# Sharing the node one-hot construction for the picked chunks between VectorE and ScalarE

A Trainium2 kernel in raw Bass, reviewed for correctness before it was run.

## The reference

~~~python
import numpy as np
import jax
import jax.numpy as jnp
def _softmax(x, axis=-1):
    return jax.nn.softmax(x, axis=axis)
def _gelu(x):
    return jax.nn.gelu(x, approximate=True)
def _silu(x):
    return jax.nn.silu(x)
def _sigmoid(x):
    return jax.nn.sigmoid(x)
def _layernorm(x, axis=-1, eps=1e-05):
    m = jnp.mean(x, axis=axis, keepdims=True)
    v = jnp.var(x, axis=axis, keepdims=True)
    return (x - m) / jnp.sqrt(v + eps)
def _scatter_add(tgt, idx, src, axis=0):
    return tgt.at[idx].add(src)
def _segment_sum(src, seg, n):
    return jax.ops.segment_sum(src, seg, n)
kernel_name = 'mk_gnn_resnorm_d1_gnn_r8_aac23d'
def setup_inputs(seed: int=0):
    np.random.seed(seed)
    _w = jnp.asarray
    def _rec_inputs():
        import jax
        import jax.numpy as jnp
        _gk = jax.random.key(seed)
        x = -0.0005121 + 1.001 * jax.random.normal(jax.random.fold_in(_gk, 1), (6250, 64), jnp.float32)
        src = jax.random.randint(jax.random.fold_in(_gk, 2), (200000,), 0, 6250, jnp.int32)
        dst = jax.random.randint(jax.random.fold_in(_gk, 3), (200000,), 0, 6250, jnp.int32)
        _o = jnp.argsort(dst, stable=True)
        src = src[_o]
        dst = dst[_o]
        edge_attr_64 = 0.000135552 + 1.00015 * jax.random.normal(jax.random.fold_in(_gk, 11), (200000, 64), jnp.float32)
        edge_weight = jax.random.uniform(jax.random.fold_in(_gk, 13), (200000,), jnp.float32, 0.0, 0.999998)
        return (x, src, dst, edge_attr_64, edge_weight)
    x, src, dst, edge_attr_64, edge_weight = _rec_inputs()
    def _L0_gnn_setup():
        import jax, jax.numpy as jnp
        import numpy as np
        N = 6250
        E = 100000
        DIN = 64
        DOUT = 64
        K = 5
        def _mixed(x, weights, edge_weights, edge_attr, Wgcn, bgcn, Wsage_s, Wsage_n, bsage, gin_eps, Wgin, bgin, Wgc1, Wgc2, bgc, Wedge, bedge, src, dst):
            n = x.shape[0]
            seg = lambda v: jax.ops.segment_sum(v, dst, num_segments=n)
            xs = x[src]
            deg_w = jnp.maximum(seg(edge_weights), 1.0)
            deg_c = jnp.maximum(seg(jnp.ones_like(edge_weights)), 1.0)
            norm = edge_weights / jnp.sqrt(deg_w[src] * deg_w[dst])
            gcn = seg(norm[:, None] * xs) @ Wgcn + bgcn
            sage = x @ Wsage_s + seg(xs) / deg_c[:, None] @ Wsage_n + bsage
            agg_w = seg(edge_weights[:, None] * xs)
            gin = ((1.0 + gin_eps) * x + agg_w) @ Wgin + bgin
            gconv = x @ Wgc1 + agg_w @ Wgc2 + bgc
            eop = seg(edge_weights[:, None] * jax.nn.relu(xs + edge_attr)) @ Wedge + bedge
            ops = jnp.stack([gcn, sage, gin, gconv, eop])
            return jnp.einsum('k,knd->nd', weights, ops)
        key = jax.random.key(seed)
        ks = jax.random.split(key, 18)
        s = 1.0 / np.sqrt(DIN)
        f32 = jnp.float32
        return {'x': jax.random.normal(ks[0], (N, DIN), f32), 'weights': jax.random.uniform(ks[1], (K,), f32), 'edge_weights': jax.random.uniform(ks[2], (E,), f32), 'edge_attr': jax.random.normal(ks[3], (E, DIN), f32), 'Wgcn': jax.random.normal(ks[4], (DIN, DOUT), f32) * s, 'bgcn': jnp.zeros((DOUT,), f32), 'Wsage_s': jax.random.normal(ks[5], (DIN, DOUT), f32) * s, 'Wsage_n': jax.random.normal(ks[6], (DIN, DOUT), f32) * s, 'bsage': jnp.zeros((DOUT,), f32), 'gin_eps': jnp.zeros((), f32), 'Wgin': jax.random.normal(ks[7], (DIN, DOUT), f32) * s, 'bgin': jnp.zeros((DOUT,), f32), 'Wgc1': jax.random.normal(ks[8], (DIN, DOUT), f32) * s, 'Wgc2': jax.random.normal(ks[9], (DIN, DOUT), f32) * s, 'bgc': jnp.zeros((DOUT,), f32), 'Wedge': jax.random.normal(ks[10], (DIN, DOUT), f32) * s, 'bedge': jnp.zeros((DOUT,), f32), 'edge_index': jax.random.randint(ks[11], (2, E), 0, N), 'with_linear': 0}
    _L0_gnn_all = _L0_gnn_setup()
    _L0_gnn_in = {k: v for k, v in _L0_gnn_all.items() if k in ('weights', 'Wgcn', 'bgcn', 'Wsage_s', 'Wsage_n', 'bsage', 'gin_eps', 'Wgin', 'bgin', 'Wgc1', 'Wgc2', 'bgc', 'Wedge', 'bedge')}
    del _L0_gnn_all
    return {'x': x, 'src': src, 'dst': dst, 'edge_attr_64': edge_attr_64, 'edge_weight': edge_weight, 'L0_gnn_weights': _L0_gnn_in['weights'], 'L0_gnn_Wgcn': _L0_gnn_in['Wgcn'], 'L0_gnn_bgcn': _L0_gnn_in['bgcn'], 'L0_gnn_Wsage_s': _L0_gnn_in['Wsage_s'], 'L0_gnn_Wsage_n': _L0_gnn_in['Wsage_n'], 'L0_gnn_bsage': _L0_gnn_in['bsage'], 'L0_gnn_gin_eps': _L0_gnn_in['gin_eps'], 'L0_gnn_Wgin': _L0_gnn_in['Wgin'], 'L0_gnn_bgin': _L0_gnn_in['bgin'], 'L0_gnn_Wgc1': _L0_gnn_in['Wgc1'], 'L0_gnn_Wgc2': _L0_gnn_in['Wgc2'], 'L0_gnn_bgc': _L0_gnn_in['bgc'], 'L0_gnn_Wedge': _L0_gnn_in['Wedge'], 'L0_gnn_bedge': _L0_gnn_in['bedge']}
def reference(x, src, dst, edge_attr_64, edge_weight, L0_gnn_weights, L0_gnn_Wgcn, L0_gnn_bgcn, L0_gnn_Wsage_s, L0_gnn_Wsage_n, L0_gnn_bsage, L0_gnn_gin_eps, L0_gnn_Wgin, L0_gnn_bgin, L0_gnn_Wgc1, L0_gnn_Wgc2, L0_gnn_bgc, L0_gnn_Wedge, L0_gnn_bedge):
    import jax
    import jax.numpy as jnp
    def _L0_gnn_ref(x, weights, edge_weights, edge_attr, Wgcn, bgcn, Wsage_s, Wsage_n, bsage, gin_eps, Wgin, bgin, Wgc1, Wgc2, bgc, Wedge, bedge, edge_index, with_linear):
        import jax, jax.numpy as jnp
        import numpy as np
        N = 6250
        E = 100000
        DIN = 64
        DOUT = 64
        K = 5
        def _mixed(x, weights, edge_weights, edge_attr, Wgcn, bgcn, Wsage_s, Wsage_n, bsage, gin_eps, Wgin, bgin, Wgc1, Wgc2, bgc, Wedge, bedge, src, dst):
            n = x.shape[0]
            seg = lambda v: jax.ops.segment_sum(v, dst, num_segments=n)
            xs = x[src]
            deg_w = jnp.maximum(seg(edge_weights), 1.0)
            deg_c = jnp.maximum(seg(jnp.ones_like(edge_weights)), 1.0)
            norm = edge_weights / jnp.sqrt(deg_w[src] * deg_w[dst])
            gcn = seg(norm[:, None] * xs) @ Wgcn + bgcn
            sage = x @ Wsage_s + seg(xs) / deg_c[:, None] @ Wsage_n + bsage
            agg_w = seg(edge_weights[:, None] * xs)
            gin = ((1.0 + gin_eps) * x + agg_w) @ Wgin + bgin
            gconv = x @ Wgc1 + agg_w @ Wgc2 + bgc
            eop = seg(edge_weights[:, None] * jax.nn.relu(xs + edge_attr)) @ Wedge + bedge
            ops = jnp.stack([gcn, sage, gin, gconv, eop])
            return jnp.einsum('k,knd->nd', weights, ops)
        src, dst = (edge_index[0], edge_index[1])
        return _mixed(x, weights, edge_weights, edge_attr, Wgcn, bgcn, Wsage_s, Wsage_n, bsage, gin_eps, Wgin, bgin, Wgc1, Wgc2, bgc, Wedge, bedge, src, dst)
    edge_index = jnp.stack([src, dst])
    x = _layernorm(x + _L0_gnn_ref(x, L0_gnn_weights, edge_weight, edge_attr_64, L0_gnn_Wgcn, L0_gnn_bgcn, L0_gnn_Wsage_s, L0_gnn_Wsage_n, L0_gnn_bsage, L0_gnn_gin_eps, L0_gnn_Wgin, L0_gnn_bgin, L0_gnn_Wgc1, L0_gnn_Wgc2, L0_gnn_bgc, L0_gnn_Wedge, L0_gnn_bedge, edge_index, 0), axis=-1)
    return x
_drawn_inputs = setup_inputs
def setup_inputs(seed=0):
    import zlib
    import numpy as np
    out = dict(_drawn_inputs(seed))
    spreads = {'L0_gnn_bgcn': (0.0, 2.0),
     'L0_gnn_bsage': (0.0, 2.0),
     'L0_gnn_bgin': (0.0, 0.396),
     'L0_gnn_bgc': (0.0, 0.627),
     'L0_gnn_bedge': (0.0, 0.8)}
    factors = {'L0_gnn_Wgcn': 64.0, 'L0_gnn_Wsage_s': 8.0, 'L0_gnn_Wsage_n': 45.703}
    for name, (base, spread) in spreads.items():
        noise = np.random.default_rng([zlib.crc32(name.encode()), seed]).standard_normal(out[name].shape)
        drawn = base * np.exp(spread * noise) if base else spread * noise
        out[name] = jnp.asarray(drawn.astype(out[name].dtype))
    for name, factor in factors.items():
        out[name] = (out[name] * factor).astype(out[name].dtype)
    return out
~~~

## The kernel before

This version passed the check below.

Parts that the change does not touch are left out, as marked.

~~~python
from contextlib import ExitStack
import concourse.bass as bass
import numpy as np
from concourse import mybir
F32 = mybir.dt.float32
F32R = mybir.dt.float32r
BF16 = mybir.dt.bfloat16
F16 = mybir.dt.float16
I32 = mybir.dt.int32
U32 = mybir.dt.uint32
ALU = mybir.AluOpType
ACT = mybir.ActivationFunctionType
AX = mybir.AxisListType
P = 128
N, D = 6250, 64
E = 200000
TILES = 8
CHUNK = P * TILES
CHUNKS = -(-E // CHUNK)
LAST_START = E - CHUNK
LAST_OLD = (CHUNKS - 1) * CHUNK - LAST_START
UNROLL = 4
ACCS = 4
LAG = 4
STEPS = CHUNKS // UNROLL
EARLY = 16
PICKED = 32
HEAD = 3
PACED = 5
BASE = EARLY + PICKED
LATE = CHUNKS - BASE
LATE_STEPS = LATE // UNROLL
EARLY_STEPS = -(-EARLY // UNROLL)
WINDOW = 40
WINDOWS = -(-N // WINDOW)
NT = -(-N // P)
NPAD = P * NT
SUMS = NPAD + WINDOW
TROW = D + 4
BLOCK = D + TROW
PART = D + 2
TOP_BITS = -(1 << 12)
BITS = WINDOW.bit_length()
SHIFTED = NT + NT
PAD = 1 << (BITS - 1)
TURNS = 8
TURN = 4
FAR = 1.0e6
EPS = 1e-5
GROUP = 7
NODE_TILES = 4
NODE_GROUPS = -(-NT // NODE_TILES)
SPLIT = 7
SLOTS = 4
HALF = TILES // 2
UNITS = 2 * PICKED
TURN_CHUNKS = 2
TURN_STEPS = TURN_CHUNKS * SLOTS // UNROLL
ROUNDS = PICKED // TURN_CHUNKS
PLAIN = 1
ROUND = 1.5 * 2.0 ** 23
assert CHUNKS == STEPS * UNROLL and EARLY % UNROLL == 0 and SLOTS == HALF and ACCS == UNROLL == LAG and NT >= WINDOW and NT % GROUP == 0 and 2 * PAD > WINDOW
assert EARLY % 2 == 0 and TURN_CHUNKS == 2 and BASE <= P and NPAD // SPLIT < 2048
assert 2 * (EARLY - 1 - PACED) - 1 <= 2 * WINDOW // TURN
assert BASE % UNROLL == 0 and SPLIT * SPLIT == NT and LATE_STEPS == EARLY_STEPS + ROUNDS * TURN_STEPS + PLAIN and TURN_CHUNKS * SLOTS % UNROLL == 0 and TURNS == 2 * TURN and 2 * WINDOW % TURN == 0
def build(nc, x, src, dst, edge_attr, edge_weight, mix, Wgcn, bgcn, Wsage_s, Wsage_n, bsage,
          gin_eps, Wgin, bgin, Wgc1, Wgc2, bgc, Wedge, bedge, out):
    ctx = ExitStack()
    with ctx:
        def sb(name, shape, dt=F32):
            return ctx.enter_context(nc.sbuf_tensor(name, shape, dt))
        def pb(name, shape):
            return ctx.enter_context(nc.psum_tensor(name, shape, F32))
        def sem(name):
            return ctx.enter_context(nc.semaphore(name))
        table = nc.dram_tensor("node_table", [NPAD, TROW], F32, kind="Internal").ap()
        key_rows = nc.dram_tensor("key_rows", [PICKED * CHUNK], F16, kind="Internal").ap()
        degree_rows = nc.dram_tensor("degree_rows", [2, NPAD], F32, kind="Internal").ap()
        LOW, HIGH = P, CHUNKS - P
# ... lines 80 to 88 left out
        FEATS, HOTS = UNROLL * TILES * BLOCK, UNROLL * TILES * 3 * WINDOW
# ... lines 90 to 138 left out
        inv_root = root_part[:, 0:NT]
        inv_count = sb("inv_count", [P, NT])
        table_sb = sums[:, 1, 0:NT * TROW].rearrange("p (t d) -> p t d", d=TROW)
        table_hi, table_lo = (sb(name, [P, NT, PART], F32R) for name in ("table_hi", "table_lo"))
        top = ring[:, FEATS:FEATS + NT * PART].rearrange("p (t d) -> p t d", d=PART)
        assert NT * TROW <= SUMS and NT * PART <= HOTS
        early_at = -(-nc.sbuf_base // 32) * 32
        early_flat = sb("early_x", [P, EARLY * TILES * D])
        early_x = early_flat[:, :].rearrange("p (c j d) -> p c j d", c=EARLY, d=D)
        row_far = early_flat[:, EARLY * TILES * D - CHUNK:EARLY * TILES * D]
        assert EARLY * TILES * D - CHUNK >= HEAD * TILES * D
        ids = sb("ids", [P, SPLIT])
        e_digit, key_flat = (scratch[:, k * PICKED * TILES:(k + 1) * PICKED * TILES] for k in range(2))
        key_bias = sb("key_bias", [P, 3])
        digit_hot = sb("digit_hot", [P, PICKED * TILES, SPLIT], BF16)
        HOT = SPLIT * P
        at_hots = HEAD * TILES * D
        assert at_hots + HALF * HOT <= EARLY * TILES * D
        node_hot = nc.alloc_sbuf_tensor_at("node_hot", [P, HALF, SPLIT, P], F32R, offset=early_at + 4 * at_hots)
        root_src = sb("root_src", [P, TILES])
        low_src = sb("low_src", [P, TILES])
        sizes = (2 * TILES * D, TILES * D, TILES * 3 * WINDOW, CHUNK, TILES * NT)
        ends = np.cumsum(sizes).tolist()
        sizes_g = (2 * HALF * BLOCK, 2 * HALF * D, HALF * 3 * WINDOW, 2 * SPLIT * PART, CHUNK)
        early = sb("early", [P, max(ends[-1], sum(sizes_g), TURNS * CHUNK // 2)])
        feat_e, attr_e, hot_e, high_e, low_e = (early[:, b - n:b] for b, n in zip(ends, sizes))
# ... lines 165 to 170 left out
        attr_g = attr_g.rearrange("p (s j d) -> p s j d", s=2, d=D)
        hot_g = hot_g.rearrange("p (j k n) -> p j k n", j=HALF, k=3)
        key_all = key_all.bitcast(F16)
        keys_of = [key_all[:, k * CHUNK:(k + 1) * CHUNK].rearrange("p (j e) -> p j e", e=P) for k in range(TURN_CHUNKS)]
# ... lines 175 to 219 left out
        OUT_BANKS = 4
# ... lines 221 to 249 left out
        relu_ready = sem("relu_ready")
        chunk_product = sem("chunk_product")
        early_idx_loaded, early_gathered = sem("early_idx_loaded"), sem("early_gathered")
        src_all_loaded, attr_e_loaded = sem("src_all_loaded"), sem("attr_e_loaded")
        distance_ready, high_ready = sem("distance_ready"), sem("high_ready")
        roots_product, early_chain, early_copied = sem("roots_product"), sem("early_chain"), sem("early_copied")
        early_summed, early_hots_ready = sem("early_summed"), sem("early_hots_ready")
        early_relu_ready, early_product, early_added = sem("early_relu_ready"), sem("early_product"), sem("early_added")
        added = sem("added")
        key_ready, key_stored = sem("key_ready"), sem("key_stored")
        key_loaded = [sem(f"key_loaded{k}") for k in range(TURN_CHUNKS)]
        key_bias_set, key_row_step = sem("key_bias_set"), sem("key_row_step")
        node_hot_made, picked = sem("node_hot_made"), sem("picked")
        pick_taken, pick_summed = sem("pick_taken"), sem("pick_summed")
        attr_g_loaded = [sem(f"attr_g_loaded{half}") for half in range(2)]
        summed_g, relu_g, hots_g_ready = sem("summed_g"), sem("relu_g"), sem("hots_g_ready")
        product_g, added_g = sem("product_g"), sem("added_g")
        weights_mixed = sem("weights_mixed")
        out_product, straightened, scaled_down = sem("out_product"), sem("straightened"), sem("scaled_down")
        centred, squared, var_ready, root_ready = sem("centred"), sem("squared"), sem("var_ready"), sem("root_ready")
        out_ready, stored = sem("out_ready"), sem("stored")
        FLIPS = 3 * 2 * (TILES // 4)
        DST_FLIPS = FLIPS // 3
        GROUPS = NT // GROUP
        SIGNS = 2 * (WINDOW + 1)
        SIGN_TURNS, WEIGHT_TURNS = -(-SIGNS // TURN), 2 * WINDOW // TURN
# ... lines 276 to 301 left out
        ROWS_LOADED = 4 * 16
# ... lines 303 to 309 left out
        X_LOADED = 3 * 16
        @block.sync
        def _(sp):
# ... lines 313 to 317 left out
            for of, to in node_rows(x, table_sb[:, :, 0:D]):
                sp.dma_start(to, of).then_inc(x_loaded, 16)
            sp.wait_ge(key_row_step, 3)
            sp.dma_start(key_rows.rearrange("(c e) -> c e", e=CHUNK), key_row16[EARLY:BASE]).then_inc(key_stored, 16)
# ... lines 322 to 328 left out
            with sp.Fori(0, n_pass) as v:
# ... lines 330 to 349 left out
                with sp.Fori(0, EARLY_STEPS - 1) as i:
                    for u in range(UNROLL):
# ... lines 352 to 354 left out
                        if u == 0:
                            sp.wait_ge(product_g, v * UNITS + 2)
                        load_early(i * UNROLL + u)
                for u in range(UNROLL):
                    c = (EARLY_STEPS - 1) * UNROLL + u
                    if c < EARLY and u % 2 == 0:
                        load_sources(c)
                    if u % 2 == 0:
                        load_attributes(EARLY_STEPS - 1, u // 2)
                    if c < EARLY:
                        load_early(c)
                sp.wait_ge(key_stored, 16)
                def load_keys(c, k, begun):
                    if begun:
                        sp.wait_ge(node_hot_made, (v * PICKED + c - 1) * 4 + 1)
                    sp.dma_start(key_all[:, k * CHUNK:(k + 1) * CHUNK], key_rows[bass.ds(c * CHUNK, CHUNK)].rearrange(
                        "(a e) -> a e", a=1).to_broadcast([P, CHUNK])).then_inc(key_loaded[k], 16)
                def load_unit(c, half):
                    sp.wait_ge(relu_g, (v * PICKED + c) * 2 + half + 1)
                    sp.dma_start(attr_g[:, half].rearrange("p j d -> p (j d)"), edge_attr[bass.ds((c + EARLY) * CHUNK, CHUNK), :].rearrange(
                        "(p j) d -> p (j d)", p=P)[:, half * HALF * D:(half + 1) * HALF * D]).then_inc(attr_g_loaded[half], 16)
                def turn(s, begun=True):
                    for m in range(TURN_CHUNKS * SLOTS):
                        k, r = m // SLOTS, m % SLOTS
                        c = s * TURN_CHUNKS + k
                        if m % 2:
                            load_attributes(EARLY_STEPS + s * TURN_STEPS + m // UNROLL, m % UNROLL // 2)
                        if r == 1:
# ... lines 383 to 389 left out
                turn(0, begun=False)
                with sp.Fori(1, ROUNDS) as s:
                    turn(s)
                load_attributes(LATE_STEPS - 1, 0)
                load_unit(PICKED - 1, 1)
                load_last()
                sp.wait_ge(rows_stored, 16)
                sp.wait_ge(picked, (v + 1) * (UNITS * HALF) + HALF)
                for k in range(2):
                    sp.dma_start(early_flat[k * D:(k + 1) * D, 0:NPAD],
                                 degree_rows[k:k + 1, :].to_broadcast([D, NPAD])).then_inc(rows_spread, 16)
            full, rest = N // NT, N % NT
            cut, n_out = full - full % 16, 0
# ... lines 403 to 415 left out
        def _(pool):
            nc.gpsimd.memset(ident[:], 0.0).then_inc(pool_chain, 1)
            nc.gpsimd.memset(row_far[:], 0.0).then_inc(pool_chain, 1)
            nc.gpsimd.memset(ones[:], 1.0).then_inc(consts, 1)
            pool.wait_ge(pool_chain, 2)
            nc.gpsimd.affine_select(out=ident[:], in_=ident[:], compare_op=ALU.not_equal, fill=1.0, base=0,
                                    pattern=[[-1, P]], channel_multiplier=1).then_inc(consts, 1)
            nc.gpsimd.affine_select(out=row_far[:, 0:LAST_OLD], in_=row_far[:, 0:LAST_OLD], compare_op=ALU.not_equal,
                                    fill=FAR, base=-(HIGH - 1), pattern=[[0, LAST_OLD]],
                                    channel_multiplier=1).then_inc(far_ready, 1)
            nc.gpsimd.iota(iota_b[:], [[1, NT]], base=0, channel_multiplier=0,
                           allow_small_or_imprecise_dtypes=True).then_inc(consts, 1)
            nc.gpsimd.iota(ids[:], [[1, SPLIT]], base=0, channel_multiplier=SPLIT,
                           allow_small_or_imprecise_dtypes=True).then_inc(consts, 1)
            for t, step, n in ((slots, 1, WINDOW), (cuts, 1, WINDOW + 1), (row_starts, NT, P + 2)):
                nc.gpsimd.iota(t, [[step, n]], base=0, channel_multiplier=0,
                               allow_small_or_imprecise_dtypes=True).then_inc(consts, 1)
            pool.wait_ge(early_idx_loaded, 16)
            def gather_early(c):
                for j in range(TILES):
                    nc.gpsimd.indirect_dma_start(
                        out=early_x[:, c, j], out_offset=None, in_=x,
                        in_offset=bass.IndirectOffsetOnAxis(ap=early_idx[:, c, j:j + 1], axis=0),
                    ).then_inc(early_gathered, 16)
            for c in range(HEAD):
                gather_early(c)
                if c == 0:
                    nc.gpsimd.iota(root_part[:, NT:NT + 1], [[0, 1]], base=0, channel_multiplier=1,
                                   allow_small_or_imprecise_dtypes=True).then_inc(consts, 1)
                    nc.gpsimd.iota(minus_mid[:], [[0, 1]], base=-(NT // 2), channel_multiplier=-NT,
                                   allow_small_or_imprecise_dtypes=True).then_inc(consts, 1)
                    nc.gpsimd.memset(table_sb[:, :, D:TROW], 0.0).then_inc(pad_x, 1)
                    nc.gpsimd.memset(table_sb[:, N % NT:, 0:D], 0.0).then_inc(pad_x, 1)
            pool.wait_ge(flip_used, FLIPS - DST_FLIPS)
            pool.wait_ge(base_stored, 1)
            n_pass = pool.value_load(passes[0:1, 0:1], min_val=1, max_val=WINDOWS)
            with pool.Fori(0, n_pass) as v:
                pool.wait_ge(product_g, v * UNITS + 2)
                pool.sem_inc(gathers_begun, 1)
                for c in range(HEAD, EARLY):
                    if c > PACED:
                        pool.wait_ge(weight_done, 2 * (c - PACED) - 1)
                    gather_early(c)
                pool.wait_ge(table_stored, 16)
                for c in range(LATE):
# ... lines 461 to 463 left out
                    pool.wait_ge(chunk_product, v * LATE + c + 1)
                    pool.sem_inc(gathers_begun, 1)
                    for j in range(TILES):
                        nc.gpsimd.indirect_dma_start(
                            out=feat[:, u, j, D:BLOCK], out_offset=None, in_=table,
                            in_offset=bass.IndirectOffsetOnAxis(ap=e_src[:, c + BASE, j:j + 1], axis=0),
                        ).then_inc(gathered[u], 16)
        @block.scalar
        def _(act):
# ... lines 473 to 484 left out
            for to in (e_w, e_src):
# ... lines 486 to 489 left out
                for g, n in groups:
                    for half in range(TILES // 4):
                        q += 1
                        act.wait_ge(flipped, q)
                        nc.scalar.copy(flip_place(to, g, n, half), flip_of(q, n)).then_inc(flip_used, 1)
            act.wait_ge(flip_used, FLIPS - DST_FLIPS)
            act.wait_ge(base_stored, 1)
# ... lines 497 to 509 left out
            act.wait_ge(flipped, FLIPS)
            nc.scalar.activation(key_row, key_row, ACT.Identity, bias=key_bias[0:BASE, 0:1], scale=1.0 / SPLIT).then_inc(key_row_step, 1)
            act.wait_ge(key_row_step, 1)
            nc.scalar.activation(key_row, key_row, ACT.Identity, bias=key_bias[0:BASE, 1:2]).then_inc(key_row_step, 1)
            act.wait_ge(key_row_step, 2)
            nc.scalar.activation(key_row16[0:BASE].rearrange("c (j e) -> c e j", e=P), key_row.rearrange("c (e j) -> c e j", j=TILES),
                                 ACT.Identity, bias=key_bias[0:BASE, 2:3]).then_inc(key_row_step, 1)
            act.wait_ge(key_stored, 16)
            act.wait_ge(zero_ready, 1)
# ... lines 519 to 528 left out
            lift_x(0)
            lift_x(1)
            for k in range(NODE_GROUPS):
                tiles = node_tiles(k)
                act.wait_ge(node_product, k + 1)
                nc.scalar.copy(parts_h[:, tiles.start * D:tiles.stop * D], node_ps[k % 2][:, 0:len(tiles) * D]).then_inc(node_taken, 1)
                if k + 2 < NODE_GROUPS:
                    lift_x(k + 2)
            act.sem_inc(relu_ready, UNROLL)
            act.sem_inc(early_relu_ready, 1)
            act.sem_inc(distance_ready, 1)
            act.sem_inc(relu_g, 2)
            act.sem_inc(rows_spread, 1)
            act.wait_ge(consts, 9)
            with act.Fori(0, n_pass) as v:
                act.wait_ge(early_gathered, early_landed(v))
                def late_chunk(i, u):
                    act.wait_ge(summed_in, v * LATE + i * UNROLL + u + 1)
                    nc.scalar.activation(feat[:, u, :, 0:D], attr[:, u], ACT.Relu).then_inc(relu_ready, 1)
                def far_sources(c, pair, k):
                    if k == 0:
                        act.wait_ge(src_all_loaded, (v * (EARLY // 2) + pair + 1) * 16)
                    act.wait_ge(roots_product, v * EARLY + c + 1)
                    nc.scalar.activation(high_e.rearrange("p (j e) -> p e j", j=TILES), src_all[:, k].rearrange("p (e j) -> p e j", j=TILES),
                                         ACT.Square, bias=minus_mid[:]).then_inc(distance_ready, 1)
                def early_step(i, chunks=UNROLL, following=True):
                    for u in range(UNROLL):
                        c = i * UNROLL + u
                        late_chunk(i, u)
                        if u < chunks:
                            act.wait_ge(early_product, v * EARLY + c + 1)
                            nc.scalar.copy(feat_e[:, :, D:2 * D], early_x[:, c]).then_inc(early_copied, 1)
                            if following or u < chunks - 1:
                                far_sources(c + 1, i * 2 + (u + 1) // 2, (u + 1) % 2)
                            act.wait_ge(early_summed, v * EARLY + c + 1)
                            nc.scalar.activation(feat_e[:, :, 0:D], attr_e, ACT.Relu).then_inc(early_relu_ready, 1)
                def relu_unit(n, half):
                    act.wait_ge(summed_g, v * UNITS + n + 1)
                    nc.scalar.activation(feat_g[:, half, :, 0:D], attr_g[:, half], ACT.Relu).then_inc(relu_g, 1)
                def turn(s, begun=True):
                    for m in range(TURN_CHUNKS * SLOTS):
                        c, r = s * TURN_CHUNKS + m // SLOTS, m % SLOTS
                        late_chunk(EARLY_STEPS + s * TURN_STEPS + m // UNROLL, m % UNROLL)
                        if r == 0 and (begun or m):
                            relu_unit(2 * c - 1, 1)
                        if r == 2:
                            relu_unit(2 * c, 0)
                far_sources(0, 0, 0)
                with act.Fori(0, EARLY_STEPS - 1) as i:
                    early_step(i)
                early_step(EARLY_STEPS - 1, following=False)
                turn(0, begun=False)
                with act.Fori(1, ROUNDS) as s:
                    turn(s)
                for i in range(LATE_STEPS - PLAIN, LATE_STEPS):
                    for u in range(UNROLL):
                        late_chunk(i, u)
                        if (i, u) == (LATE_STEPS - PLAIN, 0):
                            relu_unit(UNITS - 1, 1)
            def straighten(g):
                nc.scalar.copy(straight[g], sums_by_tile[0][:, g * GROUP:(g + 1) * GROUP]).then_inc(straightened, 1)
            act.wait_ge(added, n_pass * LATE + ACCS)
            act.wait_ge(added_g, n_pass * UNITS + 1)
            act.wait_ge(early_added, n_pass * EARLY + 1)
            for g in range(OUT_BANKS):
                straighten(g)
            for g in range(GROUPS + 1):
                if g < GROUPS:
                    act.wait_ge(centred, g + 1)
                    nc.scalar.activation(squares[:, g % 2], h[:, g * GROUP:(g + 1) * GROUP], ACT.Square).then_inc(squared, 1)
                if g + OUT_BANKS < GROUPS:
                    straighten(g + OUT_BANKS)
                if g > 0:
                    tiles = slice((g - 1) * GROUP, g * GROUP)
                    act.wait_ge(var_ready, g)
                    nc.scalar.activation(deg_root[:, tiles], var[:, tiles], ACT.Sqrt, bias=eps_ln[:], scale=1.0 / D
                                         ).then_inc(root_ready, 1)
        @block.vector
        def _(dve):
            chain = [0]
            def link(ins):
                chain[0] += 1
                ins.then_inc(dve_chain, 1)
                dve.wait_ge(dve_chain, chain[0])
            dve.sem_inc(added, ACCS)
            dve.sem_inc(early_added, 1)
            dve.sem_inc(added_g, 1)
            dve.sem_inc(pick_taken, 2)
            dve.sem_inc(node_hot_made, 1)
            nc.vector.memset(zero[:], 0.0).then_inc(zero_ready, 1)
            nc.vector.memset(eps_ln[:], EPS)
            nc.vector.memset(key_bias[:, 0:1], -(SPLIT - 1) / (2.0 * SPLIT))
            nc.vector.memset(key_bias[:, 1:2], ROUND)
            nc.vector.memset(key_bias[:, 2:3], -ROUND).then_inc(key_bias_set, 1)
            nc.vector.memset(deg_node, 0.0)
            nc.vector.memset(row_hot, 0.0)
            nc.vector.memset(least[:], 0.0)
            link(nc.vector.memset(most[:], 0.0))
            dve.wait_ge(dst_loaded, ROWS_LOADED)
            for g, n in groups:
                nc.vector.tensor_reduce(out=least[0:n, g:g + 1], in_=raw_dst[0:n, g], axis=AX.X, op=ALU.min)
# ... lines 630 to 636 left out
            nc.vector.tensor_scalar(passes[:], fits[0:1, :], 1.0 - WINDOWS, float(WINDOWS), ALU.mult, ALU.add)
            link(nc.vector.tensor_scalar(base[:], least[:], fits[:, 0:1], None, ALU.mult))
            nc.vector.tensor_scalar(row_dst[:, 0], raw_dst[:, 0], base[:, 0:1], None, ALU.subtract)
            dve.wait_ge(far_ready, 1)
# ... lines 641 to 653 left out
            lo, hi = slice(0, D), slice(D, P)
            def scaled(to, of, by):
                return nc.vector.tensor_scalar(to, of, by, None, ALU.mult)
            def plus(to, of, by):
                return nc.vector.scalar_tensor_tensor(out=to, in0=of, scalar=by, in1=to, op0=ALU.mult, op1=ALU.add)
            link(nc.vector.tensor_scalar(gin_scale[:], eps_sb[:], 1.0, mix_sb[:, 2:3], ALU.add, ALU.mult))
# ... lines 660 to 683 left out
            def window(v, count):
# ... lines 685 to 689 left out
                dve.sem_inc(windows_set, 1)
            dve.wait_ge(consts, 7)
            nc.vector.tensor_copy(at_node, base[:])
            link(nc.vector.tensor_scalar(cuts, cuts, -0.5, None, ALU.add))
            dve.wait_ge(w_lifted, 2)
            DEG_LINKS = 6 + 4 * BITS
# ... lines 696 to 780 left out
            with dve.Fori(0, n_pass) as v:
# ... lines 782 to 800 left out
                def weigh_hots(i, u):
# ... lines 802 to 804 left out
                    weigh(hot[:, u], 2, wroot[:, u]).then_inc(hots_ready, 1)
                def early_step(i, begun=True, chunks=UNROLL):
                    firsts = first_windows(dve, BASE - LAG + i * UNROLL, UNROLL)
                    for u in range(UNROLL):
# ... lines 809 to 821 left out
                def pick(n, c, half, tiles):
                    q = v * (UNITS * HALF) + n * HALF
                    for k in tiles:
                        if k == 0:
                            dve.wait_ge(product_g, v * UNITS + n - 1 + 2)
                        dve.wait_ge(picked, q + k + 1 + HALF)
                        hot_c = digit_hot[:, bass.ds(c * TILES + half * HALF + k, 1), :].to_broadcast([P, D + 1, SPLIT])
                        nc.vector.tensor_tensor(out=picks[:, k % 2], in0=pick_ps[k % 2].rearrange("p (b c) -> p c b", b=SPLIT)[:, 0:D + 1],
                                                in1=hot_c, op=ALU.mult).then_inc(pick_taken, 1)
                    for k in tiles:
                        dve.wait_ge(pick_taken, q + k + 1 + 2)
                        last = nc.vector.tensor_reduce(out=feat_g[:, half, k, D:2 * D + 1], in_=picks[:, k % 2], axis=AX.X,
                                                       op=ALU.add)
                        if k == HALF - 1:
                            last.then_inc(pick_summed, 1)
                def hot_nodes(s, k, p):
                    made = v * (2 * UNITS) + (s * TURN_CHUNKS + k) * SLOTS + p
                    to = node_hot[:, 2 * (p % 2):2 * (p % 2) + 2]
                    dve.wait_ge(key_loaded[k], (v * ROUNDS + s + 1) * 16)
                    dve.wait_ge(picked, made * 2 + 2)
                    for a in range(SPLIT):
                        last = nc.vector.tensor_scalar(to[:, :, a], keys_of[k][:, 2 * p:2 * p + 2], ids[:, a:a + 1], None, ALU.is_equal)
                    last.then_inc(node_hot_made, 1)
                def unit_features(n, c, half):
                    it = v * UNITS + n
                    tiles = slice(half * HALF, (half + 1) * HALF)
                    weights = e_w[:, bass.ds(c + EARLY, 1), tiles].rearrange("p c j -> p (c j)")
                    wins = e_win[:, bass.ds(c + EARLY, 1), tiles].rearrange("p c j -> p (c j)")
                    dve.wait_ge(product_g, it + 2)
                    window_hots(hot_g, wins, HALF)
                    dve.wait_ge(pick_summed, it + 1)
                    nc.vector.tensor_copy(w_g, weights)
                    nc.vector.tensor_tensor(out=wroot_g, in0=weights, in1=feat_g[:, half, :, 2 * D], op=ALU.mult)
                    dve.wait_ge(attr_g_loaded[half], (v * PICKED + c + 1) * 16)
                    nc.vector.tensor_tensor(out=attr_g[:, half], in0=attr_g[:, half], in1=feat_g[:, half, :, D:2 * D],
                                            op=ALU.add).then_inc(summed_g, 1)
                    dve.wait_ge(summed_g, it + 1)
                    weigh(hot_g, 1, w_g, HALF)
                    weigh(hot_g, 2, wroot_g, HALF).then_inc(hots_g_ready, 1)
                def add_unit(n, c, late_adds):
                    first, = first_windows(dve, c + EARLY, 1)
                    dve.wait_ge(product_g, v * UNITS + n + 1 + 2)
                    dve.wait_ge(added, v * LATE + late_adds + ACCS)
                    add_sums(acc_g, first, added_g)
                def turn(s, begun=True, following=True):
                    for m in range(TURN_CHUNKS * SLOTS):
                        i, u = EARLY_STEPS + s * TURN_STEPS + m // UNROLL, m % UNROLL
# ... lines 869 to 872 left out
                        if r in (1, 3) and (begun or m > SLOTS):
                            dve.wait_ge(added_g, v * UNITS + 2 * c + (r == 3))
                        elif m < 2 and not begun:
                            dve.wait_ge(early_added, v * EARLY + EARLY + m)
                        add(i * UNROLL + u - LAG, u - LAG, firsts[u])
                        weigh_hots(i, u)
                        if m == 0 and not begun:
                            add_early(EARLY - 1, EARLY - LAG + 1)
                            dve.wait_ge(rows_spread, v * 32 + 1)
                            hot_nodes(s, 0, 0)
                        if r:
# ... lines 884 to 909 left out
                def add_sums(acc, first, done):
# ... lines 911 to 915 left out
                    last.then_inc(done, 1)
                def window_hots(to, wins, n=TILES):
                    return nc.vector.tensor_tensor(
                        out=to[:, :, 0], in0=wins.unsqueeze(2).to_broadcast([P, n, WINDOW]),
                        in1=iota_ps[:, 0:WINDOW].unsqueeze(1).to_broadcast([P, n, WINDOW]), op=ALU.is_equal)
                def weigh(to, k, by, n=TILES):
                    return nc.vector.tensor_tensor(out=to[:, :, k], in0=to[:, :, 0],
                                                   in1=by.unsqueeze(2).to_broadcast([P, n, WINDOW]), op=ALU.mult)
# ... lines 924 to 958 left out
                for i in range(LATE_STEPS - PLAIN, LATE_STEPS):
                    firsts = first_windows(dve, BASE - LAG + i * UNROLL, UNROLL)
                    for u in range(UNROLL):
                        slot = (i - LATE_STEPS + PLAIN) * UNROLL + u
                        features(i, u, last=i == LATE_STEPS - 1)
                        if slot in (1, 3):
                            dve.wait_ge(added_g, v * UNITS + UNITS + (slot == 3))
                        add(i * UNROLL + u - LAG, u - LAG, firsts[u])
                        weigh_hots(i, u)
# ... lines 968 to 982 left out
            def combine(g):
                tiles = slice(g * GROUP, (g + 1) * GROUP)
                dve.wait_ge(out_product, g + 1)
                nc.vector.tensor_tensor(out=h[:, tiles], in0=sum_ps[g % OUT_BANKS], in1=h_node[:, tiles],
                                        op=ALU.add).then_inc(centred, 1)
            def scale(g):
                tiles = slice(g * GROUP, (g + 1) * GROUP)
                dve.wait_ge(root_ready, g + 1)
                link(nc.vector.reciprocal(var[:, tiles], deg_root[:, tiles]))
                nc.vector.tensor_tensor(out=h[:, tiles], in0=h[:, tiles], in1=per_node(var, tiles), op=ALU.mult).then_inc(out_ready, 1)
            dve.wait_ge(rows_spread, n_pass * 32 + 1)
            dve.wait_ge(added, n_pass * LATE + ACCS)
            dve.wait_ge(added_g, n_pass * UNITS + 1)
            dve.wait_ge(early_added, n_pass * EARLY + 1)
            dve.wait_ge(node_taken, NODE_GROUPS)
# ... lines 998 to 1012 left out
        def _(pe):
# ... lines 1014 to 1017 left out
            pe.sem_inc(product_g, 2)
            pe.wait_ge(consts, 7)
            pe.wait_ge(unfit_ready, 1)
            nc.tensor.matmul(misc_ps[:, 0:1], ones[:], unfit_any[:], start=True, stop=True).then_inc(unfit_counted, 1)
            pe.wait_ge(base_ready, 1)
            for g, n in groups:
# ... lines 1024 to 1080 left out
            with pe.Fori(0, n_pass) as v:
                def segment_sums(to, features, hots, tiles=TILES):
                    for j in range(tiles):
                        last = nc.tensor.matmul(to[:, 0:3 * WINDOW], features[:, j, 0:2 * D],
                                                hots[:, j].rearrange("p k n -> p (k n)"),
                                                start=(j == 0), stop=(j == tiles - 1))
                    return last
                def late_chunk(i, u):
                    it = v * LATE + i * UNROLL + u
                    pe.wait_ge(relu_ready, it + 1 + UNROLL)
                    pe.wait_ge(hots_ready, it + 1)
                    pe.wait_ge(added, it + 1)
                    segment_sums(acc_ps[u], feat[:, u], hot[:, u]).then_inc(chunk_product, 1)
                def pick_tile(n, k):
                    q = v * (UNITS * HALF) + n * HALF + k
                    pe.wait_ge(table_split, 2)
                    pe.wait_ge(early_added, v * EARLY + EARLY + 1)
                    pe.wait_ge(node_hot_made, v * (2 * UNITS) + n * 2 + k // 2 + 2)
                    pe.wait_ge(pick_taken, q + 1)
                    for a in range(SPLIT):
                        for part in (table_hi, table_lo):
                            last = nc.tensor.matmul(pick_ps[k % 2], node_hot[:, k, a],
                                                    part[:, a * SPLIT:(a + 1) * SPLIT].rearrange("p b c -> p (b c)"),
                                                    start=a == 0 and part is table_hi, stop=a == SPLIT - 1 and part is table_lo)
                    last.then_inc(picked, 1)
                def unit_product(n, half):
                    it = v * UNITS + n
                    pe.wait_ge(relu_g, it + 1 + 2)
                    pe.wait_ge(hots_g_ready, it + 1)
                    pe.wait_ge(added_g, it + 1)
                    segment_sums(acc_g, feat_g[:, half], hot_g, HALF).then_inc(product_g, 1)
                def turn(s, begun=True):
                    for m in range(TURN_CHUNKS * SLOTS):
                        i, u = EARLY_STEPS + s * TURN_STEPS + m // UNROLL, m % UNROLL
                        c, r = s * TURN_CHUNKS + m // SLOTS, m % SLOTS
                        late_chunk(i, u)
                        for pair in range(2):
                            pick_tile(2 * c + r // 2, 2 * (r % 2) + pair)
                        if r == 3:
                            unit_product(2 * c, 0)
                        if r == 1 and (begun or m > SLOTS):
                            unit_product(2 * c - 1, 1)
                def early_step(i, chunks=UNROLL):
                    for u in range(UNROLL):
                        e = v * EARLY + i * UNROLL + u
                        if u < chunks:
                            pe.wait_ge(pick_taken, v * (UNITS * HALF) + 2)
                            pe.wait_ge(high_ready, e + 1)
                            for j in range(TILES):
# ... lines 1130 to 1159 left out
INPUTS = ("x", "src", "dst", "edge_attr_64", "edge_weight", "L0_gnn_weights", "L0_gnn_Wgcn", "L0_gnn_bgcn",
          "L0_gnn_Wsage_s", "L0_gnn_Wsage_n", "L0_gnn_bsage", "L0_gnn_gin_eps", "L0_gnn_Wgin", "L0_gnn_bgin",
          "L0_gnn_Wgc1", "L0_gnn_Wgc2", "L0_gnn_bgc", "L0_gnn_Wedge", "L0_gnn_bedge")
def kernel(**inputs):
# ... lines 1164 to 1167 left out
    for name in INPUTS:
# ... lines 1169 to 1172 left out
        args.append(nc.dram_tensor(f"in_{name}", a.shape, mybir.dt.from_np(a.dtype), kind="ExternalInput").ap())
    out = nc.dram_tensor("out", (N, D), F32, kind="ExternalOutput").ap()
# ... lines 1175 to 1177 left out
~~~

## The change

For the picked chunks, each node lookup needs a one-hot over seven key digits per tile, and VectorE built all seven slices with `is_equal`. This version leaves slices 0 to 3 on VectorE and moves slices 4 to 6 to ScalarE. ScalarE squares the difference between key and id, then takes `Relu(1 - 2*d)`, which is 1 at distance zero and 0 at any other integer distance. Each engine gets its own completion semaphore, and the key loader and the picking matmuls wait on both.

~~~diff
--- before.py
+++ after.py
@@ -57,8 +57,9 @@
 TURN_CHUNKS = 2
 TURN_STEPS = TURN_CHUNKS * SLOTS // UNROLL
 ROUNDS = PICKED // TURN_CHUNKS
 PLAIN = 1
+LOW_A = 4
 ROUND = 1.5 * 2.0 ** 23
 assert CHUNKS == STEPS * UNROLL and EARLY % UNROLL == 0 and SLOTS == HALF and ACCS == UNROLL == LAG and NT >= WINDOW and NT % GROUP == 0 and 2 * PAD > WINDOW
 assert EARLY % 2 == 0 and TURN_CHUNKS == 2 and BASE <= P and NPAD // SPLIT < 2048
 assert 2 * (EARLY - 1 - PACED) - 1 <= 2 * WINDOW // TURN
@@ -147,8 +148,9 @@
         early_x = early_flat[:, :].rearrange("p (c j d) -> p c j d", c=EARLY, d=D)
         row_far = early_flat[:, EARLY * TILES * D - CHUNK:EARLY * TILES * D]
         assert EARLY * TILES * D - CHUNK >= HEAD * TILES * D
         ids = sb("ids", [P, SPLIT])
+        minus_ids = sb("minus_ids", [P, SPLIT])
         e_digit, key_flat = (scratch[:, k * PICKED * TILES:(k + 1) * PICKED * TILES] for k in range(2))
         key_bias = sb("key_bias", [P, 3])
         digit_hot = sb("digit_hot", [P, PICKED * TILES, SPLIT], BF16)
         HOT = SPLIT * P
@@ -258,9 +260,9 @@
         added = sem("added")
         key_ready, key_stored = sem("key_ready"), sem("key_stored")
         key_loaded = [sem(f"key_loaded{k}") for k in range(TURN_CHUNKS)]
         key_bias_set, key_row_step = sem("key_bias_set"), sem("key_row_step")
-        node_hot_made, picked = sem("node_hot_made"), sem("picked")
+        low_hot_made, node_far, node_hot_made, picked = sem("low_hot_made"), sem("node_far"), sem("node_hot_made"), sem("picked")
         pick_taken, pick_summed = sem("pick_taken"), sem("pick_summed")
         attr_g_loaded = [sem(f"attr_g_loaded{half}") for half in range(2)]
         summed_g, relu_g, hots_g_ready = sem("summed_g"), sem("relu_g"), sem("hots_g_ready")
         product_g, added_g = sem("product_g"), sem("added_g")
@@ -366,8 +368,9 @@
                 sp.wait_ge(key_stored, 16)
                 def load_keys(c, k, begun):
                     if begun:
                         sp.wait_ge(node_hot_made, (v * PICKED + c - 1) * 4 + 1)
+                        sp.wait_ge(low_hot_made, (v * PICKED + c - 1) * 4 + 1)
                     sp.dma_start(key_all[:, k * CHUNK:(k + 1) * CHUNK], key_rows[bass.ds(c * CHUNK, CHUNK)].rearrange(
                         "(a e) -> a e", a=1).to_broadcast([P, CHUNK])).then_inc(key_loaded[k], 16)
                 def load_unit(c, half):
                     sp.wait_ge(relu_g, (v * PICKED + c) * 2 + half + 1)
@@ -442,8 +445,10 @@
                 if c == 0:
                     nc.gpsimd.iota(root_part[:, NT:NT + 1], [[0, 1]], base=0, channel_multiplier=1,
                                    allow_small_or_imprecise_dtypes=True).then_inc(consts, 1)
                     nc.gpsimd.iota(minus_mid[:], [[0, 1]], base=-(NT // 2), channel_multiplier=-NT,
+                                   allow_small_or_imprecise_dtypes=True).then_inc(consts, 1)
+                    nc.gpsimd.iota(minus_ids[:], [[-1, SPLIT]], base=0, channel_multiplier=-SPLIT,
                                    allow_small_or_imprecise_dtypes=True).then_inc(consts, 1)
                     nc.gpsimd.memset(table_sb[:, :, D:TROW], 0.0).then_inc(pad_x, 1)
                     nc.gpsimd.memset(table_sb[:, N % NT:, 0:D], 0.0).then_inc(pad_x, 1)
             pool.wait_ge(flip_used, FLIPS - DST_FLIPS)
@@ -537,10 +542,11 @@
             act.sem_inc(relu_ready, UNROLL)
             act.sem_inc(early_relu_ready, 1)
             act.sem_inc(distance_ready, 1)
             act.sem_inc(relu_g, 2)
+            act.sem_inc(node_hot_made, 1)
             act.sem_inc(rows_spread, 1)
-            act.wait_ge(consts, 9)
+            act.wait_ge(consts, 10)
             with act.Fori(0, n_pass) as v:
                 act.wait_ge(early_gathered, early_landed(v))
                 def late_chunk(i, u):
                     act.wait_ge(summed_in, v * LATE + i * UNROLL + u + 1)
@@ -564,11 +570,22 @@
                             nc.scalar.activation(feat_e[:, :, 0:D], attr_e, ACT.Relu).then_inc(early_relu_ready, 1)
                 def relu_unit(n, half):
                     act.wait_ge(summed_g, v * UNITS + n + 1)
                     nc.scalar.activation(feat_g[:, half, :, 0:D], attr_g[:, half], ACT.Relu).then_inc(relu_g, 1)
+                def hot_nodes(s, n, k, half, pair):
+                    made = v * (2 * UNITS) + n * 2 + pair
+                    to, tile = node_hot[:, 2 * pair:2 * pair + 2], half * HALF + 2 * pair
+                    act.wait_ge(key_loaded[k], (v * ROUNDS + s + 1) * 16)
+                    act.wait_ge(picked, made * 2 + 2)
+                    for a in range(LOW_A, SPLIT):
+                        last = nc.scalar.activation(to[:, :, a], keys_of[k][:, tile:tile + 2], ACT.Square, bias=minus_ids[:, a:a + 1])
+                    last.then_inc(node_far, 1)
+                    act.wait_ge(node_far, made + 1)
+                    nc.scalar.activation(to[:, :, LOW_A:], to[:, :, LOW_A:].bitcast(F32), ACT.Relu, bias=ones[:, 0:1], scale=-2.0).then_inc(node_hot_made, 1)
                 def turn(s, begun=True):
                     for m in range(TURN_CHUNKS * SLOTS):
                         c, r = s * TURN_CHUNKS + m // SLOTS, m % SLOTS
+                        hot_nodes(s, 2 * c + r // 2, m // SLOTS, r // 2, r % 2)
                         late_chunk(EARLY_STEPS + s * TURN_STEPS + m // UNROLL, m % UNROLL)
                         if r == 0 and (begun or m):
                             relu_unit(2 * c - 1, 1)
                         if r == 2:
@@ -576,8 +593,9 @@
                 far_sources(0, 0, 0)
                 with act.Fori(0, EARLY_STEPS - 1) as i:
                     early_step(i)
                 early_step(EARLY_STEPS - 1, following=False)
+                act.wait_ge(rows_spread, v * 32 + 1)
                 turn(0, begun=False)
                 with act.Fori(1, ROUNDS) as s:
                     turn(s)
                 for i in range(LATE_STEPS - PLAIN, LATE_STEPS):
@@ -613,9 +631,9 @@
             dve.sem_inc(added, ACCS)
             dve.sem_inc(early_added, 1)
             dve.sem_inc(added_g, 1)
             dve.sem_inc(pick_taken, 2)
-            dve.sem_inc(node_hot_made, 1)
+            dve.sem_inc(low_hot_made, 1)
             nc.vector.memset(zero[:], 0.0).then_inc(zero_ready, 1)
             nc.vector.memset(eps_ln[:], EPS)
             nc.vector.memset(key_bias[:, 0:1], -(SPLIT - 1) / (2.0 * SPLIT))
             nc.vector.memset(key_bias[:, 1:2], ROUND)
@@ -838,11 +856,11 @@
                     made = v * (2 * UNITS) + (s * TURN_CHUNKS + k) * SLOTS + p
                     to = node_hot[:, 2 * (p % 2):2 * (p % 2) + 2]
                     dve.wait_ge(key_loaded[k], (v * ROUNDS + s + 1) * 16)
                     dve.wait_ge(picked, made * 2 + 2)
-                    for a in range(SPLIT):
+                    for a in range(LOW_A):
                         last = nc.vector.tensor_scalar(to[:, :, a], keys_of[k][:, 2 * p:2 * p + 2], ids[:, a:a + 1], None, ALU.is_equal)
-                    last.then_inc(node_hot_made, 1)
+                    last.then_inc(low_hot_made, 1)
                 def unit_features(n, c, half):
                     it = v * UNITS + n
                     tiles = slice(half * HALF, (half + 1) * HALF)
                     weights = e_w[:, bass.ds(c + EARLY, 1), tiles].rearrange("p c j -> p (c j)")
@@ -1094,8 +1112,9 @@
                 def pick_tile(n, k):
                     q = v * (UNITS * HALF) + n * HALF + k
                     pe.wait_ge(table_split, 2)
                     pe.wait_ge(early_added, v * EARLY + EARLY + 1)
+                    pe.wait_ge(low_hot_made, v * (2 * UNITS) + n * 2 + k // 2 + 2)
                     pe.wait_ge(node_hot_made, v * (2 * UNITS) + n * 2 + k // 2 + 2)
                     pe.wait_ge(pick_taken, q + 1)
                     for a in range(SPLIT):
                         for part in (table_hi, table_lo):
~~~

## The check

The check is the build for the chip, then a run in the instruction-level simulator with its race detector on. The run must end, and the outputs must be finite and agree with the reference within bounds. The ways it can end:

A. it passes
B. a data race: two accesses to the same memory (SBUF, PSUM or DRAM) that nothing orders, a PSUM bank conflict among them
C. a semaphore race: a wait that different increments can meet, or an increment or clear that is not ordered with a wait and can change what the wait sees
D. deadlock or hang: instructions wait on each other for ever, whether the build finds the cycle, the simulator stops, or the run times out
E. NaN or inf turns up in an output or on the way
F. wrong values: finite, but they differ from the reference by more than the check allows
G. a read of memory that was never written or still holds another tile's data, or an access out of bounds
H. the build refuses the kernel: no space, an operand or instruction that the hardware rules do not allow, or a check of the builder such as low-precision accumulation
I. the chip stops the program with an error

## The review, before the run

**Numerics.**
- `ids[p,a] = 7p + a`; the new iota (`[[-1, SPLIT]]`, `channel_multiplier=-SPLIT`) gives exactly its negative.
- Keys are integers below 896, exact in F16.
- The square is 0 or at least 1, so Relu of `1 - 2d` gives 1 or 0. Rounding of the F32R intermediate cannot move a nonzero square to 0.

**Indices.**
- ScalarE uses `made = v*128 + n*2 + pair` with `n = 2c + r//2`, which is `v*128 + 4c + r`. VectorE's formula is the same with `p = r`.
- The key slice `half*HALF + 2*pair` equals `2p`.
- Shapes agree: `to[:, :, a]` and the key slice are both [P, 2, 128].
- The engines write disjoint slices (0–3 and 4–6). `feat` already has interleaved strided writers, so this adds no new kind of access.

**Semaphore counts.**
- `low_hot_made` and `node_hot_made` each start at 1 and gain 128 per pass. `pick_tile` waits for `n*2 + k//2 + 2`, which is made + 2, on both.
- `node_far` starts at 0 and ScalarE waits for made + 1. The last Square's increment covers the earlier ones in FIFO order, and the wait protects the in-place Relu.
- `consts` rises from 9 to 10 increments, and ScalarE waits for 10, so `minus_ids` and `ones` are written first.

**Reuse of `node_hot`.** A pair slot was last read by tiles 2·made−4 and 2·made−3. With the initial HALF = 4, those are done at picked = 2·made+2, the value both writers wait for.

**Reuse of keys.** Loading chunk c waits for `(c-1)*4+1` on both semaphores, meaning chunk c−2 is fully built. ScalarE's increment sits on the Relu, after the Squares that read the keys. The next DMA on `key_loaded[k]` is thus ordered after both engines' waits.

**Alias with `early_x`.**
- `node_hot` covers columns 1536 to 5119 of `early_flat`, chunks 3 to 9.
- ScalarE may now write before VectorE reaches `add_early(EARLY-1, ...)`.
- By then ScalarE has finished its own copies and waited for `early_summed` of chunk 15, which should cover VectorE's visible use of these rows. All early gathers were awaited at loop entry.
- The row-broadcast DMA of a previous pass is covered by `act.wait_ge(rows_spread, v * 32 + 1)`. The same pass's broadcast waits for all picks.

**Liveness, the place that deserves the least trust.** `hot_nodes` now stands before `late_chunk` in ScalarE's stream. Relu of slot m therefore waits for the picks of slot m−2 and for the chunk's keys.
- The picks of slot m−2 need VectorE to take those of slot m−3. VectorE must do that before it finishes its own hot build for slot m, since that build waits for the picks of slot m−2. None of this needs Relu of slot m.
- Picks of slot m already depended on Relu of slot m through PE order, so the extra ScalarE dependency adds no later edge.
- SP's visible attribute loads depend on Relu four slots back. VectorE already needed chunk c's keys before the features of that chunk's first slot, so for c ≥ 1 the key load cannot depend on that slot's Relu.
- For chunk 0, VectorE's features precede its key wait, so that argument is weaker. The visible SP waits there concern only the last early step and the store of the key rows.

**Remaining doubts.**
- `ones[:, 0:1]` as bias assumes `ones` is F32 and never overlaid by a later buffer; its allocation is not shown.
- `minus_ids` adds 28 bytes per partition to a crowded SBUF.
- The same-size `bitcast(F32)` on a strided view should be accepted.
- Square and Relu with a per-partition bias need no new engine feature. PSUM use is unchanged.

Chances: A 80%, B 4%, C 2%, D 5%, E 1%, F 3%, G 1%, H 4%, I 0%.

Forecast: A

## The result

The version passed the check. It also gave the right result on a Trainium2 chip.

## An earlier try

An earlier version of this change failed with a data race:

~~~text
RaceCondition: Single-core race (core 0)
READ(scratch) without proper synchronization with prior op WRITE(scratch) which is Pool instruction #16, but this READ is only synchronized with Pool instructions through #15.
Prior Instruction I-498 :  PL Iota out=[dt.float32@scratch_set+179:[[1568, 128], [1, 130]]] pattern=[[49, 130]] base=0 channel_multiplier=0  update:S[consts]++1
Current Instruction I-6398 : DVE TensorScalarPtr out=[dt.float32@ring_set+4096:[[8064, 128], [1, 130]]] in=[dt.float32@scratch_set+179:[[1568, 128], [1, 130]], dt.float32@ring_set+4698:[[8064, 128], [1, 1]]] op0=AluOpType.is_le reverse0=False op1=AluOpType.bypass reverse1=False apply_transpose=False is_tensor_scalar_addr=False is_scalar_tensor_tensor=False is_tensor_tensor_scan=False negate_second_output=False 
~~~

From that version to this one:

~~~diff
--- before.py
+++ after.py
@@ -422,38 +422,38 @@
             nc.gpsimd.memset(ones[:], 1.0).then_inc(consts, 1)
             pool.wait_ge(pool_chain, 2)
             nc.gpsimd.affine_select(out=ident[:], in_=ident[:], compare_op=ALU.not_equal, fill=1.0, base=0,
                                     pattern=[[-1, P]], channel_multiplier=1).then_inc(consts, 1)
             nc.gpsimd.affine_select(out=row_far[:, 0:LAST_OLD], in_=row_far[:, 0:LAST_OLD], compare_op=ALU.not_equal,
                                     fill=FAR, base=-(HIGH - 1), pattern=[[0, LAST_OLD]],
                                     channel_multiplier=1).then_inc(far_ready, 1)
             nc.gpsimd.iota(iota_b[:], [[1, NT]], base=0, channel_multiplier=0,
                            allow_small_or_imprecise_dtypes=True).then_inc(consts, 1)
-            nc.gpsimd.iota(minus_ids[:], [[-1, SPLIT]], base=0, channel_multiplier=-SPLIT,
-                           allow_small_or_imprecise_dtypes=True).then_inc(consts, 1)
             nc.gpsimd.iota(ids[:], [[1, SPLIT]], base=0, channel_multiplier=SPLIT,
                            allow_small_or_imprecise_dtypes=True).then_inc(consts, 1)
             for t, step, n in ((slots, 1, WINDOW), (cuts, 1, WINDOW + 1), (row_starts, NT, P + 2)):
                 nc.gpsimd.iota(t, [[step, n]], base=0, channel_multiplier=0,
                                allow_small_or_imprecise_dtypes=True).then_inc(consts, 1)
             pool.wait_ge(early_idx_loaded, 16)
             def gather_early(c):
                 for j in range(TILES):
                     nc.gpsimd.indirect_dma_start(
                         out=early_x[:, c, j], out_offset=None, in_=x,
                         in_offset=bass.IndirectOffsetOnAxis(ap=early_idx[:, c, j:j + 1], axis=0),
                     ).then_inc(early_gathered, 16)
             for c in range(HEAD):
                 gather_early(c)
                 if c == 0:
                     nc.gpsimd.iota(root_part[:, NT:NT + 1], [[0, 1]], base=0, channel_multiplier=1,
                                    allow_small_or_imprecise_dtypes=True).then_inc(consts, 1)
                     nc.gpsimd.iota(minus_mid[:], [[0, 1]], base=-(NT // 2), channel_multiplier=-NT,
+                                   allow_small_or_imprecise_dtypes=True).then_inc(consts, 1)
+                    nc.gpsimd.iota(minus_ids[:], [[-1, SPLIT]], base=0, channel_multiplier=-SPLIT,
                                    allow_small_or_imprecise_dtypes=True).then_inc(consts, 1)
                     nc.gpsimd.memset(table_sb[:, :, D:TROW], 0.0).then_inc(pad_x, 1)
                     nc.gpsimd.memset(table_sb[:, N % NT:, 0:D], 0.0).then_inc(pad_x, 1)
             pool.wait_ge(flip_used, FLIPS - DST_FLIPS)
             pool.wait_ge(base_stored, 1)
             n_pass = pool.value_load(passes[0:1, 0:1], min_val=1, max_val=WINDOWS)
             with pool.Fori(0, n_pass) as v:
                 pool.wait_ge(product_g, v * UNITS + 2)
                 pool.sem_inc(gathers_begun, 1)
~~~

## Which parts matter

Each of these was run through the same check:

- the change without its part at lines 446 to 542 (from `allow_small_or_imprecise_dtypes=True).then_inc(consts, 1)`) of the kernel before: read memory that it had not written, or went out of bounds ("RuntimeError: Attempt to read data for sbuf tensor minus_ids (id: 38) accessed memory that's uninitialized")
- the change without its part at lines 568 to 571 (from `def turn(s, begun=True):`) of the kernel before: deadlocked ("DeadlockException: Deadlock detected! / simulate(): machine quiescent with 7 timeline(s) still parked — deadlock: /   core 0 I-11380: parked on SemWait { wait: SyncWait { sync_type: semaphore, id: 179, ant_name: Some("node_hot_made"), wait_mode: sem_ge_reg, wait_value: None, wait_reg: Some("PE_tmp_11375") }, receive_overhead_ns: 12 }")

## Why

**The shared `consts` semaphore.** ScalarE, VectorE and PE wait on one counter, so the place of an increment matters as well as the total. In this version Pool's increments come in the order `ones`, `ident`, `iota_b`, `ids`, `slots`, `cuts`, `row_starts`, `root_part`, `minus_mid`, `minus_ids`. The value 7 is therefore reached at `row_starts`, and `dve.wait_ge(consts, 7)` and `pe.wait_ge(consts, 7)` keep their old meaning. ScalarE's `act.wait_ge(consts, 10)` waits for all ten, which covers `minus_ids` and `ones`.

The earlier try put `minus_ids` fourth. Then 7 meant `cuts`, and `row_starts` was eighth. The race report fits this count. The prior write is the iota with `pattern=[[49, 130]]`, which is step NT over P + 2 elements, so it is `row_starts`. It is Pool #16, while the reader was ordered only through #15. The reading line is among those left out, but the printed VectorE wait of 7 is consistent with it. A buffer that the change never mentions was the one that raced.

Lines 446 to 542 span the iota, the priming `act.sem_inc(node_hot_made, 1)` and the raised wait; without that part `minus_ids` is read uninitialised. Keeping the iota but leaving the wait at 9 would leave `minus_ids` uncovered by that wait itself (not run).

**The second completion semaphore.** `act.sem_inc(node_hot_made, 1)` primes the count. Each `hot_nodes` call on ScalarE adds one, on its Relu. In `pick_tile`, PE waits on `low_hot_made` and then on `node_hot_made`, both for `v * (2 * UNITS) + n * 2 + k // 2 + 2`. The first tile, with v, n and k all 0, needs 2.

Leaving out ScalarE's `hot_nodes` and its call leaves the count at 1, and PE parks on `node_hot_made`, as the deadlock message shows. The missing increment is the one on the Relu in `hot_nodes`, placed ahead of `late_chunk` in ScalarE's turn.

**Reuse of `node_hot`.** Both writers wait for `picked` at `made * 2 + 2`. `picked` carries an offset of HALF = 4, as VectorE's `q + k + 1 + HALF` shows. For `made` = 2 the wait is for 6, so tiles 0 and 1 are done before their slot is overwritten. A smaller threshold could race with the matmuls (not run).

**Reuse of the keys.** Before loading chunk c with `begun` set, SP waits for `(v * PICKED + c - 1) * 4 + 1` on both semaphores. In the first pass that is the primed 1 plus four builds for each of chunks 0 to c−2. Together the two waits cover both engines' reads before the DMA overwrites the keys.

**The alias with `early_x`.** ScalarE's copies out of `early_x` precede `turn(0, begun=False)` in its own stream, and it has waited for `early_summed`. The new `act.wait_ge(rows_spread, v * 32 + 1)` orders the previous pass's row broadcast before its writes.

**Numerics.** Keys and ids are integers, so the squared distance is 0 or at least 1. `scale=-2.0` with bias 1 puts the cut at one half, far from both values, so small rounding cannot flip a result. `act.wait_ge(node_far, made + 1)` orders the in-place Relu after the Squares.

**Not settled.** No run removes the `rows_spread` wait, the `node_far` wait or either of SP's waits alone. `passes` depends on the data, and nothing printed tells how many passes the check took, so the arithmetic in `v` beyond the first pass may not have been exercised.

## On a chip

The version also gave the right result on a Trainium2 chip, so Square, Relu and the F32R one-hot hold there for these inputs. One good run does not exclude a timing-dependent ordering fault; the evidence shown against one is the check's race detector, which this version passed. The Trainium skill's page "ScalarE: Activation LUTs" lists square and relu at a 1 ULP generation budget; an error of that size in a square of at least 1 still leaves the Relu at 0.

## The review in hindsight

The forecast was right. It rested on counting both hot semaphores against `pick_tile` and `load_keys`, on the `picked` arithmetic for slot reuse, and on the argument that the new ScalarE step adds no later edge to the wait cycle.

One step was thin: "`consts` rises from 9 to 10 increments, and ScalarE waits for 10, so `minus_ids` and `ones` are written first." It checked the new total and the new waiter only. It did not ask what the existing `dve.wait_ge(consts, 7)` and `pe.wait_ge(consts, 7)` cover after an insertion. That is exactly where the earlier try raced, with the same total and another position. Listing Pool's ten increments in printed order would have shown that the first seven are unchanged. The conclusion holds, but this suspicion was never raised. The review put its least trust in liveness instead, and the pass bears out its conclusion there.

## What to carry to other kernels

When an increment is added to a counter that several engines wait on at different thresholds, list the increments in issue order and check again what every older threshold covers. An insertion in the middle shifts all later ones, and the buffer that races may be one that the change does not touch; where one engine makes every increment in order, appending after the last leaves what the older thresholds cover unchanged. When a producer is split over two engines, order every consumer and every reload of the shared input after both; here each engine has its own semaphore, and `pick_tile` and `load_keys` wait on both. A consumer that waits for a count which only its missing second producer would reach parks for ever.
